# A change to a kernel

A Trainium2 kernel in raw Bass. Each change is traced through the code before it is run; then its result is given, and at the end why.

## The inputs

From the reference program:

~~~python
kernel_name = 'mk_prb_d1_jaxref_r8_591e25'
~~~

The reference program's inputs, by name, type and shape:

~~~text
L0_attn_x: float32 [8, 256, 128]
L0_attn_WQ: float32 [16, 8, 128]
L0_attn_WK: float32 [16, 8, 128]
L0_attn_WV: float32 [16, 8, 128]
L0_attn_WO: float32 [128, 128]
L0_attn_gamma: float32 [128]
L0_attn_beta: float32 [128]
L0_ffn_expert_tokens: float32 [8, 128]
L0_ffn_W1: float32 [8, 128, 512]
L0_ffn_b1: float32 [8, 512]
L0_ffn_W2: float32 [8, 512, 512]
L0_ffn_b2: float32 [8, 512]
L0_ffn_W3: float32 [8, 512, 128]
L0_ffn_b3: float32 [8, 128]
~~~

## The kernel

This version passes the check below. Parts that the changes do not touch are left out, as marked.

~~~python
import numpy as np
import concourse.bass as bass
from concourse import mybir
F32 = mybir.dt.float32
F32R = mybir.dt.float32r
BF16 = mybir.dt.bfloat16
F16 = mybir.dt.float16
I32 = mybir.dt.int32
U32 = mybir.dt.uint32
ALU = mybir.AluOpType
ACT = mybir.ActivationFunctionType
AX = mybir.AxisListType
NTOK, D, HID, NEXP = 2048, 128, 512, 8
NB, SEQ, NHEAD = 8, 256, 16
NPAIR, NONE = 16, 7
NT = 2 * NPAIR + NONE
NTP = 40
KINDS = "PPPPSPPSPPSPPSPPSPPSPPS"
NS = len(KINDS)
SLOTS, PLACE = [], []
for kind in KINDS:
    n, ones = len(PLACE), KINDS[:len(SLOTS)].count("S")
    if kind == "P":
        PLACE += [2 * (len(SLOTS) - ones), 2 * (len(SLOTS) - ones) + 1]
    else:
        PLACE.append(2 * NPAIR + ones)
    SLOTS.append(tuple(range(n, len(PLACE))))
# ... lines 28 to 34 stand in the diff
C_TAB = 512
C_P = 1536
C_IT = 1537
C_K = 1577
C_L = 1593
C_SP = 1657
C_SR = 1680
# ... lines 42 to 48 stand in the diff
W_A = 778
def constants():
    c = np.zeros((128, C_N), np.float32)
    p = np.arange(128)
    c[:, C_ID:C_ID + 128] = np.eye(128)
    c[:, C_MASK:C_MASK + 128] = p[None, :] >= p[:, None]
# ... lines 55 to 66 left out
    c[:, C_P] = p
    c[:, C_IT:C_IT + NTP] = np.arange(NTP)
    ends = np.array([PLACE[ts[-1]] for ts in SLOTS])
    c[:, C_SP:C_SP + NS] = ends
    c[:, C_SR:C_SR + NS] = NT - 1 - ends
    c[:, C_K:C_K + 16] = 128 * np.arange(16)
    e = np.arange(8)
# ... lines 74 to 79 stand in the diff
    b[:, B_TRI:B_TRI + 128] = p[:, None] < p[None, :]
    b[:, B_ONE:B_ONE + 128] = 1
    return c, b
def moe_retention_kernel(nc, x, wts, wa, w2, cf, cb, out):
    def at(name, cols, dt, off, parts=128):
        return nc.alloc_sbuf_tensor_at(name, [parts, cols], dt, offset=off)
    room, place = [16512], {}
    def sb(name, cols, dt=F32):
        place[name] = room[0]
        t_ = at(name, cols, dt, room[0])
        room[0] += (cols * (2 if dt in (BF16, F16) else 4) + 31) // 32 * 32
        assert room[0] <= 229368, name
        return t_
    w2h = [sb(f"w2h{i}", 2048, F32R) for i in range(3)]
    w2l = [sb(f"w2l{i}", 2048, F32R) for i in range(3)]
    raw = [at(f"raw{i}", 2048, F32, place[f"w2l{i}"]) for i in range(3)]
    was = [sb(f"wa{i}", W_N) for i in range(5)]
    xg = [sb(f"xg{i}", 128) for i in range(8)]
    xf = [sb(f"xf{i}", 256) for i in range(2)]
    g1 = sb("g1", 1024)
    h1h = [sb(f"h1h{i}", 1024, F32R) for i in range(2)]
    h1l = [sb(f"h1l{i}", 1024, F32R) for i in range(2)]
    h2 = [sb(f"h2{i}", 1024) for i in range(2)]
    g2 = sb("g2", 512)
    ys = [sb(f"ys{i}", 128) for i in range(8)]
    ident = sb("ident", 128)
# ... lines 106 to 123 stand in the diff
    o = [place["h20"] + 2560]
    def scratch(name, cols, dt=F32):
        t_ = at(name, cols, dt, o[0])
        o[0] += (cols * (2 if dt in (BF16, F16) else 4) + 31) // 32 * 32
        return t_
    prod = scratch("prod", 256)
    past = scratch("past", 7 * NS)
    assert o[0] <= place["g2"]
    o[0] = place["g1"]
    sc, s0, s1, eq, cm = (scratch(n, 128) for n in ("sc", "s0", "s1", "eq", "cm"))
    pick = scratch("pick", 256)
    assert o[0] <= place["h1h0"]
    o[0] = place["g2"]
    mx = scratch("mx", 16)
# ... lines 138 to 142 left out
    tbg, exb, sel = scratch("tbg", NTP), scratch("exb", NS), scratch("sel", NS)
    tbe = scratch("tbe", NTP)
    assert o[0] <= place["ys0"]
    ps = [nc.alloc_psum_tensor(f"ps{i}", [128, 512], F32) for i in range(8)]
# ... lines 147 to 154 left out
    tok = small[:, C_T - C_P:C_T - C_P + 16]
    wgt = small[:, C_W - C_P:C_W - C_P + 8]
    own = small[:, C_B - C_P:C_B - C_P + 4]
    b_io, b_tri, b_one = (cbs[:, 128 * i:128 * i + 128] for i in range(3))
    S = nc.alloc_semaphore
    V, A, G, T, P = nc.vector, nc.scalar, nc.gpsimd, nc.tensor, nc.sync
    r3 = lambda ap, a, b: ap.rearrange("p (a b) -> p a b", a=a, b=b)
# ... lines 162 to 178 stand in the diff
    mvv = mv[:].rearrange("p (t k) -> p t k", k=2)
    psd = ps[3][:, 256:392]
    xt = x.rearrange("(t p) d -> p t d", p=128)
    xv = xn[:].rearrange("p (t d) -> p t d", d=128)
    ov = out.rearrange("(b c p) d -> b p c d", p=128, c=2)
    first = lambda i: SLOTS[i][0]
    last = lambda i: SLOTS[i][-1]
# ... lines 186 to 200 stand in the diff
        if i and len(SLOTS[i - 1]) == 1:
# ... lines 202 to 209 stand in the diff
    big = {u: n for n, u in enumerate(order)}
    ring = lambda u: ps[RING[big[u] % 5]]
    def emptied(u):
        kind, t = u
        if kind == "sc":
            return ev_sem(t)
        if kind == "xt":
            return a_xf, t + 1
        if kind == "l1":
            return a_g1, t + 1
# ... lines 220 to 236 stand in the diff
            adds.append(("s", i - 2))
        adds += [("y", f // STEPS - 2) for f in steps_of[i] if f % STEPS == 0 and 2 <= f // STEPS < NB + 2]
    adds += [("s", NS - 2), ("s", NS - 1)]
    added, total = {}, 0
    for u in adds:
# ... lines 242 to 248 stand in the diff
            if i >= 5:
                P.wait_ge(v_ys, last(i - 5) + 1)
            P.dma_start(r3(was[i % 5][:], 4, W_N // 4),
                        wa[bass.ds(e, 1)].rearrange("e p (c k) -> (e p) c k", c=4)).then_inc(d_wa[i % 5], 16)
        def load_second(i):
            e = nc.sync.value_load(exi[0:1, i:i + 1], min_val=0, max_val=NEXP - 1)
            if i >= 3:
                P.wait_ge(t_l2, last(i - 3) + 1)
            P.dma_start(r3(raw[i % 3][:], 4, 512),
# ... lines 258 to 272 stand in the diff
        load_small(2)
        P.wait_ge(d_xn, 16)
        P.wait_ge(a_ev, unit["x", 3] + 1)
        load_second(2)
        for i in range(NS - 3):
# ... lines 278 to 307 stand in the diff
                A.wait_ge(t_qk, 8 * (b - 1))
            for m in range(4):
                e = A.activation(r3(qx[b % 2][:], 2, 512)[:, :, 128 * m:128 * m + 128],
                                 r3(qk[:, 512 * b:512 * b + 256], 2, 128), ACT.Copy, scale=own[:, m:m + 1])
            e.then_inc(a_qx, 1)
        def half_b3(i):
# ... lines 314 to 324 stand in the diff
            else:
                A.wait_ge(g_vz, 2)
                A.wait_ge(a_ev, all_units)
            for c in range(2):
                e = A.copy(vm[c][:].rearrange("p (g m u) -> p g m u", g=4, m=4)[:, :, :, 0:8],
                           vsb[:, 256 * b + 128 * c:256 * b + 128 * c + 128].rearrange("p (g m u) -> p g m u", g=4, m=4))
            e.then_inc(a_vm, 1)
        def copy_kt(b):
# ... lines 333 to 335 left out
            A.copy(kt[:], ps[7][:, 256:384]).then_inc(a_kt, 1)
        def copy_rt(b):
            A.wait_ge(t_av, 8 * b + 8)
# ... lines 339 to 342 left out
            A.copy(rt[:], ps[7][:, 0:256]).then_inc(a_rt, 1)
        def square(b):
# ... lines 345 to 347 left out
            A.activation(sq[:], ps[6][:, 0:256], ACT.Square).then_inc(a_sq, 1)
        def affine(b):
            A.wait_ge(t_back, b + 1)
            A.activation(sq[:], ps[6][:, 256:512], ACT.Identity, bias=wt[:, W_G + 1:W_G + 2], scale=wt[:, W_G:W_G + 1]).then_inc(a_an, 1)
        def copy_y(b):
            A.wait_ge(t_y, b + 1)
            if b:
                A.wait_ge(d_s, added["y", b - 1][1])
            A.copy(ob[:], ps[6][:, 0:256]).then_inc(a_y, 1)
        def step(f):
            b, k = divmod(f, STEPS)
            before, here = 1 <= b <= NB, b < NB
            if k == 0:
                if before:
                    copy_rt(b - 1)
                if here:
                    copy_kt(b)
                    unpack_v(b)
            if k == 1 and before:
# ... lines 367 to 379 stand in the diff
            if i >= 3:
                A.wait_ge(t_l2, last(i - 3) + 1)
            A.copy(w2h[i % 3][:], raw[i % 3][:]).then_inc(a_w2h, 1)
        def copy_xf(i):
            n = wid(i)
# ... lines 385 to 387 left out
            A.copy(xf[i % 2][:, 0:n], ring(("xt", i))[:, 0:n]).then_inc(a_xf, 1)
        def gelu1(t):
            i = slot_of[t]
            n = wid(i)
            bank = ring(("l1", t))
# ... lines 393 to 395 left out
            A.wait_ge(d_wa[i % 5], 16 * (i // 5 + 1))
            half = t - first(i)
            for k in range(512 // n):
                c = 512 // n * half + k
                e = A.activation(g1[:, n * c:n * c + n], bank[:, n * k:n * k + n], ACT.Gelu,
                                 bias=was[i % 5][:, W_B1 + c:W_B1 + c + 1])
            e.then_inc(a_g1, 1)
        def h1_high(t):
# ... lines 404 to 408 left out
            A.copy(h1h[i % 2][:, cols], g1[:, cols]).then_inc(a_h1h, 1)
        def gelu2(t):
            i = slot_of[t]
            n = wid(i)
            if n == 128:
                A.wait_ge(t_hT, single[t] + 1)
                bank = ring(("t2", t))
            else:
                A.wait_ge(t_l2, t + 1)
                bank = ring(("l2", t))
            if i >= 2:
                A.wait_ge(t_l3, last(i - 2) + 1)
            half = t - first(i)
            for k in range(512 // n):
                c = 512 // n * half + k
                e = A.activation(h2[i % 2][:, n * c:n * c + n], bank[:, n * k:n * k + n], ACT.Gelu,
# ... lines 425 to 465 stand in the diff
                for t in SLOTS[i + 1]:
                    gelu1(t)
                    h1_high(t)
            if i and wid(i - 1) == 128:
                gelu2(last(i - 1))
            if i + 2 < NS:
                copy_xf(i + 2)
            for f in steps_of[i][:1]:
                step(f)
            if i + 1 < NS:
# ... lines 476 to 482 stand in the diff
        disp = [0]
        def dstep(ins):
            disp[0] += 1
            ins.then_inc(v_disp, 1)
# ... lines 487 to 506 stand in the diff
            chained()
            dstep(V.tensor_reduce(mx[:], eqv, AX.X, ALU.max))
            chained()
            dstep(V.tensor_tensor(pk[:, k], eqv, per_t(mx[:]), ALU.is_equal))
        def chosen():
            chained()
            dstep(V.tensor_tensor(msk[:], pick[:, 0:128], pick[:, 128:256], ALU.add))
        def positions():
            V.wait_ge(t_cnt, 1)
# ... lines 516 to 576 left out
        def tile_rows(j):
            bt3 = r3(bt[:, 16 * NTP * j:16 * NTP * (j + 1)], 16, NTP)
            if j == 0:
                V.wait_ge(v_disp, D_DST)
            V.tensor_tensor(bt3, iot.unsqueeze(1).to_broadcast([128, 16, NTP]),
                            dtf[:, 16 * j:16 * j + 16].unsqueeze(2).to_broadcast([128, 16, NTP]),
                            ALU.is_equal).then_inc(v_bt, 1)
            V.wait_ge(v_bt, 2 * j + 1)
            V.tensor_tensor(bt3, bt3, tok.unsqueeze(2).to_broadcast([128, 16, NTP]), ALU.mult).then_inc(v_bt, 1)
        def one_hots(q):
            V.wait_ge(v_disp, D_DST)
            V.tensor_tensor(r3(oh[q][:], 8, 128), b_io.unsqueeze(1).to_broadcast([128, 8, 128]),
                            dpf[:, 8 * q:8 * q + 8].unsqueeze(2).to_broadcast([128, 8, 128]),
                            ALU.is_equal).then_inc(v_oh, 1)
# ... lines 591 to 599 stand in the diff
            for t in range(4 * g, 4 * g + 4):
                e = V.bn_stats(st[:, 6 * t:6 * t + 6], xn[:, 128 * t:128 * t + 128])
            e.then_inc(v_bn, 1)
            V.wait_ge(v_bn, g + 1)
# ... lines 604 to 619 stand in the diff
            V.wait_ge(d_tab, 16)
            V.tensor_tensor(qk[:, w], qk[:, w], tab[:, 0:512], ALU.mult).then_inc(v_t, 1)
            V.tensor_tensor(qs[:, w], qs[:, w], tab[:, 512:1024], ALU.mult).then_inc(v_t, 1)
            V.wait_ge(v_t, 2 * b + 2)
            V.tensor_tensor(qk[:, w], qk[:, w], qs[:, w], ALU.add).then_inc(v_rot, 1)
        def evac(n):
            V.wait_ge(t_qk, n + 1)
            if n >= 4:
                V.wait_ge(t_av, n - 3)
            V.wait_ge(d_cs, 16)
            V.tensor_tensor(r3(pt[n % 4][:], 4, 128), r3(ring(("sc", n))[:], 4, 128),
                            cmask.unsqueeze(1).to_broadcast([128, 4, 128]), ALU.mult).then_inc(v_p, 1)
        def mask_s(b):
# ... lines 633 to 635 left out
            V.tensor_tensor(smt[:], ps[7][:, 384:512], cblk, ALU.mult).then_inc(v_smt, 1)
        def norm(b):
            V.wait_ge(a_sq, b + 1)
            if b:
                V.wait_ge(v_rn, b)
            V.tensor_reduce(vr[:], r3(sq[:], 32, 8), AX.X, ALU.add).then_inc(v_gn, 1)
            V.wait_ge(v_gn, GN * b + 1)
            V.tensor_scalar(hv[:], vr[:], -0.0625, -0.5e-5, ALU.mult, ALU.add).then_inc(v_gn, 1)
            V.tensor_scalar(vr[:], vr[:], 0.125, 1e-5, ALU.mult, ALU.add).then_inc(v_gn, 1)
# ... lines 645 to 647 left out
            V.tensor_scalar(yn[:].bitcast(I32), tn[:].bitcast(I32), -1, 1597463007, ALU.mult, ALU.add).then_inc(v_gn, 1)
            for k in range(3):
                V.wait_ge(v_gn, GN * b + 3 * k + 5)
                V.tensor_tensor(tn[:], yn[:], yn[:], ALU.mult).then_inc(v_gn, 1)
                V.wait_ge(v_gn, GN * b + 3 * k + 6)
                V.tensor_tensor(tn[:], tn[:], hv[:], ALU.mult).then_inc(v_gn, 1)
                V.wait_ge(v_gn, GN * b + 3 * k + 7)
                V.scalar_tensor_tensor(yn[:], tn[:], 1.5, yn[:], ALU.add, ALU.mult).then_inc(v_gn, 1)
# ... lines 656 to 658 left out
            V.tensor_tensor(r3(rn[:], 32, 8), r3(ps[6][:, 0:256], 32, 8), yn[:].unsqueeze(2).to_broadcast([128, 32, 8]),
                            ALU.mult).then_inc(v_rn, 1)
        def step(f):
            b, k = divmod(f, STEPS)
            if k == 1 and b < NB:
# ... lines 664 to 672 stand in the diff
        def h1_low(t):
            i = slot_of[t]
            cols = slice(512 * (t - first(i)), 512 * (t - first(i)) + 512)
            V.wait_ge(a_h1h, t + 1)
            if i >= 2:
                V.wait_ge(t_l2, last(i - 2) + 1)
            V.tensor_tensor(h1l[i % 2][:, cols], g1[:, cols], h1h[i % 2][:, cols], ALU.subtract).then_inc(v_h1l, 1)
        def w2_low(i, half):
            cols = slice(1024 * half, 1024 * half + 1024)
            V.wait_ge(a_w2h, i + 1)
            V.tensor_tensor(w2l[i % 3][:, cols], raw[i % 3][:, cols], w2h[i % 3][:, cols].bitcast(F32),
                            ALU.subtract).then_inc(v_w2l, 1)
        def copy_g2(t):
# ... lines 686 to 688 left out
            V.tensor_copy(g2[:], ring(("l2", t))[:]).then_inc(v_g2, 1)
        def out3(t):
            i = slot_of[t]
            V.wait_ge(t_l3, last(i) + 1)
            if t >= 8:
                V.wait_ge(d_s, added["s", slot_of[t - 8]][1])
            half = 128 * (t - first(i))
            V.wait_ge(a_b3, i + 1)
# ... lines 697 to 716 stand in the diff
        tile_rows(0)
        one_hots(0)
        one_hots(1)
# ... lines 720 to 735 stand in the diff
                    out3(t)
            if i and wid(i - 1) == 128:
                copy_g2(last(i - 1))
            lows = SLOTS[i + 1] if i + 1 < NS else ()
            for t in lows[:1]:
                h1_low(t)
            for f in steps_of[i][:1]:
# ... lines 743 to 745 left out
            if i + 1 < NS:
                w2_low(i + 1, 0)
            for f in steps_of[i][1:]:
                step(f)
            if i + 1 < NS:
                w2_low(i + 1, 1)
        for t in SLOTS[NS - 2]:
            out3(t)
# ... lines 754 to 764 stand in the diff
            c = PLACE[t]
            G.indirect_dma_start(xg[t % 8][:], None, xnd,
                                 bass.IndirectOffsetOnAxis(ap=gidx[:, c:c + 1], axis=0)).then_inc(d_g[t % 8], 16)
        def scatter(i):
            for t in SLOTS[i]:
                c = PLACE[t]
                G.wait_ge(v_ys, t + 1)
                if added["s", i][0]:
                    G.wait_ge(d_s, added["s", i][0])
                else:
                    G.wait_ge(d_out, 16)
                G.indirect_dma_start(out, bass.IndirectOffsetOnAxis(ap=sidx[:, c:c + 1], axis=0), ys[t % 8][:], None,
                                     bounds_check=NTOK - 1, oob_is_err=False, compute_op=ALU.add).then_inc(d_s, 16)
        def add_y(b):
            G.wait_ge(a_y, b + 1)
            if added["y", b][0]:
                G.wait_ge(d_s, added["y", b][0])
            else:
                G.wait_ge(d_out, 16)
            G.dma_start(ov[b], ob[:].rearrange("p (c d) -> p c d", c=2), accum_op=ALU.add).then_inc(d_s, 16)
        def step(f):
            b, k = divmod(f, STEPS)
            if k == 0 and 2 <= b < NB + 2:
# ... lines 788 to 799 stand in the diff
            for f in steps_of[i][:1]:
                step(f)
            if i + 4 < NS:
                for t in SLOTS[i + 4]:
                    gather(t)
            for f in steps_of[i][1:]:
                step(f)
        scatter(NS - 2)
        scatter(NS - 1)
        G.wait_ge(d_s, total)
    def tensor():
        def empty_bank(u):
# ... lines 812 to 837 stand in the diff
            bank = empty_bank(("v", j))
            for k in range(4):
                e = mm(bank[:, 128 * k:128 * k + 128], xnt[:, 512 * j + 128 * k:512 * j + 128 * k + 128],
                       wt[:, W_V:W_V + 128])
            e.then_inc(t_u, 1)
        def count_slots():
            mv3 = r3(msk[:], 16, 8)
            T.wait_ge(v_disp, D_MSK)
            T.wait_ge(v_cb, 1)
            mm(psd[:, 0:128], b_tri, msk[:], True, False)
            for t in range(16):
                e = mm(r3(psd[:, 8 * (t + 1):136], 16 - t, 8), b_one, mv3[:, t:t + 1, :].to_broadcast([128, 16 - t, 8]),
                       False, t == 15)
            e.then_inc(t_cnt, 1)
        def place_tokens(q):
            T.wait_ge(v_bt, 2 if q < 2 else 4)
            T.wait_ge(v_oh, q + 1)
            for i in range(8 * q, 8 * q + 8):
                e = mm(psd[:, 0:NTP], oh[q][:, 128 * (i % 8):128 * (i % 8) + 128], bt[:, NTP * i:NTP * i + NTP], i == 0,
                       i == 31)
            if q == 3:
# ... lines 859 to 866 stand in the diff
            mm(ps[7][:, 384:512], kt[:], vsb[:, 256 * b:256 * b + 128]).then_inc(t_s, 1)
        def score(b, c):
            T.wait_ge(a_qx, b + 1)
            k0 = 512 * b + 256 + 128 * c
            for g in range(4):
                bank = free_bank(("sc", 8 * b + 4 * c + g))
                rows = slice(32 * g, 32 * g + 32)
                mm(bank[:], qk[rows, k0:k0 + 128], qx[b % 2][rows, 512 * c:512 * c + 512]).then_inc(t_qk, 1)
        def cross(b):
            T.wait_ge(v_smt, b + 1)
            mm(ps[7][:, 128:256], smt[:], qk[:, 512 * b + 128:512 * b + 256], True, False).then_inc(t_cross, 1)
        def av(b, c):
            T.wait_ge(a_vm, b + 1)
            if b and c == 0:
                T.wait_ge(a_rt, b)
            for m in range(4):
# ... lines 883 to 889 stand in the diff
                    if m == 3:
                        e.then_inc(t_av, 1)
        def centre(b):
            T.wait_ge(a_rt, b + 1)
            if b:
                T.wait_ge(a_y, b)
# ... lines 896 to 903 left out
        def w_out(b):
            T.wait_ge(a_an, b + 1)
# ... lines 906 to 908 left out
        def step(f):
            b, k = divmod(f, STEPS)
            before, here = 1 <= b <= NB, b < NB
            if k == 0:
                if here:
                    k_trans(b)
                    score(b, 0)
                if 2 <= b < NB + 2:
                    w_out(b - 2)
            elif k == 1:
                if here:
                    av(b, 0)
                    s_mat(b)
                if before:
                    centre(b - 1)
            elif k == 2 and here:
                score(b, 1)
            elif k == 3:
                if here:
                    cross(b)
                    av(b, 1)
                if before:
                    back(b - 1)
        def free_bank(u):
            n = big[u]
            if n >= 5:
# ... lines 935 to 940 stand in the diff
                half = 128 * (t - first(i))
                T.transpose(bank[:, half:half + 128], xg[t % 8][:], ident[:]).then_inc(t_gT, 1)
        def layer1(t):
            i = slot_of[t]
            n = wid(i)
            T.wait_ge(a_xf, i + 1)
            T.wait_ge(d_wa[i % 5], 16 * (i // 5 + 1))
            bank = free_bank(("l1", t))
# ... lines 949 to 952 left out
        def layer2(t):
# ... lines 954 to 957 left out
            bank = free_bank(("l2", t))
# ... lines 959 to 975 left out
        def trans2(t):
            T.wait_ge(v_g2, single[t] + 1)
            bank = free_bank(("t2", t))
# ... lines 979 to 981 left out
        def layer3(t):
# ... lines 983 to 985 left out
            if i == 0:
                T.wait_ge(v_disp, D_ALL)
            if i:
                T.wait_ge(v_ys, last(i - 1) + 1)
            half = 128 * (t - first(i))
            for c in range(4):
                e = mm(ps[3][:, half:half + 128], h2[i % 2][:, n * c + half:n * c + half + 128],
# ... lines 993 to 1023 stand in the diff
                    layer1(t)
            if i and wid(i - 1) == 128:
# ... lines 1026 to 1033 stand in the diff
                for t in SLOTS[i - 1]:
                    layer3(t)
        trans2(NT - 1)
        layer3(NT - 1)
    with nc.Block() as block:
        @block.sync
        def _(eng):
            sync()
        @block.scalar
        def _(eng):
            scalar()
        @block.vector
        def _(eng):
            vector()
        @block.gpsimd
        def _(eng):
            gpsimd()
        @block.tensor
        def _(eng):
            tensor()
def kernel(**inputs):
# ... lines 1055 to 1057 left out
    cf, cb = constants()
# ... lines 1059 to 1080 left out
~~~

## The check

Each version is built for the chip and then run in the instruction-level simulator with its race detector on. The run must end, and the outputs must be finite and agree with the reference within bounds. A version can fail by a data race, a semaphore race, a deadlock, NaN or inf, wrong values, a read of memory that it has not written, or a refusal by the build. The simulator fills memory that was never written with NaN and refuses most reads of bytes that still belong to an earlier tile. The race detector takes semaphore waits and drains, with what follows from them, as order. Queue order serves between TensorE's matmuls and transposes, except in the row-tile case below; on another engine it does not order a compute instruction's write after an earlier compute instruction's read, whatever the distance. It also counts as data races, when nothing orders them, two engines on one PSUM bank and 32-partition quadrant, reads included; two matmuls from different row tiles of one tiling mode into one bank and quadrant; and two Pool instructions in which different Q7 cores both read or both write the same 16 partitions, the cores being counted from each operand's start partition. A wait on an engine's compute instruction covers its earlier compute instructions. Most reads of SBUF or PSUM bytes last written under another tensor's name are refused, padding included.

## Change 1, to the kernel above

~~~diff
--- before.py
+++ after.py
@@ -28,7 +28,6 @@
 W_1, W_B1, W_B2, W_3, W_B3 = 0, 512, 516, 520, 1032
 W_N = 1160
 STEPS = 4
-EARLY = 5
 RING = (0, 1, 2, 4, 5)
 GN = 14
 C_ID, C_MASK, C_BLK, C_CEN = 0, 128, 256, 384
@@ -42,7 +41,8 @@
 C_W = 1703
 C_T = 1711
 C_B = 1727
-C_N = 1731
+C_CM = 1731
+C_N = 1859
 B_IO, B_TRI, B_ONE = 0, 128, 256
 B_N = 384
 W_Q, W_K, W_V, W_O, W_QS, W_KS, W_E, W_G = 0, 128, 256, 384, 512, 640, 768, 776
@@ -74,6 +74,7 @@
     c[:, C_L:C_L + 64] = (e[None, :] < e[:, None]).reshape(1, 64)
     c[:, C_T:C_T + 16] = 128 * np.arange(16)[None, :] + p[:, None] + 1
     c[:, C_W:C_W + 8] = 8 - e[None, :]
+    c[:, C_CM:C_CM + 128] = np.eye(128) - 1.0 / 128
     c[:, C_B:C_B + 4] = (p[:, None] // 8) % 4 == np.arange(4)[None, :]
     b = np.zeros((128, B_N), np.float32)
     b[:, B_IO:B_IO + 128] = p[None, :]
@@ -106,18 +107,20 @@
     gidx, sidx = sb("gidx", NTP, U32), sb("sidx", NTP, U32)
     ex, exi = sb("ex", NS), sb("exi", NS, I32)
     cs, tab, wt = sb("cs", 384), sb("tab", 1024), sb("wt", W_A)
-    small, cbs = sb("small", C_N - C_P), sb("cbs", B_N, F16)
+    small, cbs = sb("small", C_CM - C_P), sb("cbs", B_N, F16)
     vsb = sb("vsb", 2048)
     qk, qs = sb("qk", 4096), sb("qs", 4096)
     qx = [sb(f"qx{i}", 1024) for i in range(2)]
     pt = [sb(f"pt{i}", 512) for i in range(4)]
     vm = [sb(f"vm{i}", 640) for i in range(2)]
-    kt, smt = sb("kt", 128), sb("smt", 128)
+    kt, smt, ec = sb("kt", 128), sb("smt", 128), sb("ec", 8)
     rt, sq, rn, ob = sb("rt", 256), sb("sq", 256), sb("rn", 256), sb("ob", 256)
     vr, hv, yn, tn = (sb(n, 32) for n in ("vr", "hv", "yn", "tn"))
     mv, st, rstd, nb, eps = sb("mv", 32), sb("st", 96), sb("rstd", 16), sb("nb", 16), sb("eps", 2)
     xn = at("xn", 2048, F32, place["w2l2"])
     cbf = at("cbf", B_N, F32, place["w2l1"])
+    xrt = at("xrt", 2048, F32, place["w2h0"])
+    cen = at("cen", 128, F32, place["w2h1"])
     xnt = at("xnt", 2048, F32, place["h1l0"])
     oh = [at(f"oh{i}", 1024, F16, place["h1h0"] + 2048 * i) for i in range(4)]
     bt = at("bt", 32 * NTP, F16, place["h20"])
@@ -162,17 +165,17 @@
     mm = lambda o_, l, r, s=True, p=True: T.matmul(o_, l, r, start=s, stop=p, skip_group_check=True)
     d_x, d_g, d_w2, d_wa = ([S(f"d_{n}{i}") for i in range(k)] for n, k in
                             (("x", 4), ("g", 8), ("w2", 3), ("wa", 5)))
-    d_small, d_id, d_wt, d_tab, d_cs, d_cb, d_xn, d_out, d_s = (
-        S(f"d_{n}") for n in ("small", "id", "wt", "tab", "cs", "cb", "xn", "out", "s"))
-    v_bn, v_mv, v_rs, v_nb, v_xn, v_cb, v_disp, v_bt, v_oh = (
-        S(f"v_{n}") for n in ("bn", "mv", "rs", "nb", "xn", "cb", "disp", "bt", "oh"))
+    d_small, d_id, d_we, d_cen, d_wt, d_tab, d_cs, d_cb, d_xn, d_out, d_s = (
+        S(f"d_{n}") for n in ("small", "id", "we", "cen", "wt", "tab", "cs", "cb", "xn", "out", "s"))
+    v_ec, v_bn, v_mv, v_rs, v_nb, v_xn, v_cb, v_disp, v_bt, v_oh = (
+        S(f"v_{n}") for n in ("ec", "bn", "mv", "rs", "nb", "xn", "cb", "disp", "bt", "oh"))
     v_t, v_rot, v_p, v_smt, v_gn, v_rn = (S(f"v_{n}") for n in ("t", "rot", "p", "smt", "gn", "rn"))
     v_h1l, v_w2l, v_g2, v_ys = (S(f"v_{n}") for n in ("h1l", "w2l", "g2", "ys"))
-    a_sd, a_xn, a_ev, a_qx, a_p, a_kt, a_vm, a_rt, a_sq, a_an, a_y = (
-        S(f"a_{n}") for n in ("sd", "xn", "ev", "qx", "p", "kt", "vm", "rt", "sq", "an", "y"))
+    a_sd, a_xn, a_ev, a_qx, a_kt, a_vm, a_rt, a_sq, a_an, a_y = (
+        S(f"a_{n}") for n in ("sd", "xn", "ev", "qx", "kt", "vm", "rt", "sq", "an", "y"))
     a_xf, a_g1, a_h1h, a_h2, a_w2h, a_b3 = (S(f"a_{n}") for n in ("xf", "g1", "h1h", "h2", "w2h", "b3"))
-    g_vz, g_p = (S(f"g_{n}") for n in ("vz", "p"))
-    t_u, t_sc, t_cnt, t_tb = (S(f"t_{n}") for n in ("u", "sc", "cnt", "tb"))
+    g_vz = S("g_vz")
+    t_ec, t_u, t_sc, t_cnt, t_tb = (S(f"t_{n}") for n in ("ec", "u", "sc", "cnt", "tb"))
     t_kt, t_s, t_qk, t_av, t_cross, t_cen, t_back, t_y = (
         S(f"t_{n}") for n in ("kt", "s", "qk", "av", "cross", "cen", "back", "y"))
     t_gT, t_l1, t_l2, t_hT, t_l3 = (S(f"t_{n}") for n in ("gT", "l1", "l2", "hT", "l3"))
@@ -186,15 +189,13 @@
     wid = lambda i: 128 * len(SLOTS[i])
     single = {ts[0]: j for j, ts in enumerate(ts for ts in SLOTS if len(ts) == 1)}
     slot_of = {t: i for i, ts in enumerate(SLOTS) for t in ts}
-    steps_of, f = {}, EARLY
-    for i in range(NS):
-        n = 2 if len(SLOTS[i]) == 2 else 0
-        steps_of[i] = list(range(f, f + n))
-        f += n
+    TWO = [i for i in range(1, NS) if len(SLOTS[i]) == 2 or i in (4, 7, 10, 13, 16)]
+    steps_of = {i: [0] if i == 0 else [2 * TWO.index(i) + 1, 2 * TWO.index(i) + 2] if i in TWO else [] for i in range(NS)}
+    parts = lambda i: (steps_of[i][:1], steps_of[i][1:]) if len(SLOTS[i]) == 2 else (steps_of[i],)
     def scored(f):
         b, k = divmod(f, STEPS)
         return [("sc", 8 * b + 2 * k + g) for g in range(4)] if b < NB and k in (0, 2) else []
-    order = scored(0) + scored(2) + [("xt", 0)] + [("l1", t) for t in SLOTS[0]] + [("xt", 1)] + scored(4)
+    order = [("xt", 0)] + [("l1", t) for t in SLOTS[0]] + [("xt", 1)]
     for i in range(NS):
         if i + 1 < NS:
             order += [("l1", t) for t in SLOTS[i + 1]]
@@ -202,8 +203,8 @@
             order.append(("t2", SLOTS[i - 1][0]))
         if i + 2 < NS:
             order.append(("xt", i + 2))
-        for h, t in enumerate(SLOTS[i]):
-            for f in steps_of[i][h:h + 1]:
+        for t, fs in zip(SLOTS[i], parts(i)):
+            for f in fs:
                 order += scored(f)
             order.append(("l2", t))
     order.append(("t2", SLOTS[NS - 1][0]))
@@ -220,17 +221,14 @@
         if kind == "l2" and len(SLOTS[slot_of[t]]) == 1:
             return v_g2, single[t] + 1
         return a_h2, t + 1
-    UNITS = [("x", j) for j in range(4)]
-    for j in range(4):
-        UNITS += [("q", j), ("qs", j), ("k", j), ("ks", j), ("v", j)]
+    UNITS = [("r", 0), ("r", 1), ("r", 2), ("r", 3), ("x", 0), ("q", 0), ("qs", 0), ("x", 1), ("k", 0), ("ks", 0),
+             ("v", 0), ("x", 2), ("q", 1), ("qs", 1), ("k", 1), ("ks", 1), ("v", 1), ("x", 3), ("q", 2), ("qs", 2),
+             ("k", 2), ("ks", 2), ("v", 2), ("q", 3), ("qs", 3), ("k", 3), ("ks", 3), ("v", 3)]
     unit = {u: n for n, u in enumerate(UNITS)}
     UBANK = (0, 1, 2, 4, 5, 6, 7)
     ubank = lambda u: ps[UBANK[unit[u] % 7]]
     all_units = len(UNITS)
-    by_act = lambda n: n < 4
-    upto = lambda n, act: sum(by_act(m) == act for m in range(n + 1))
-    p_sem = lambda n: (g_p if by_act(n) else v_p, upto(n, by_act(n)))
-    ev_sem = lambda n: (a_p if by_act(n) else v_p, upto(n, by_act(n)))
+    ev_sem = lambda n: (v_p, n + 1)
     adds = []
     for i in range(NS):
         if i >= 2:
@@ -242,7 +240,7 @@
         n = 16 * len(SLOTS[u[1]]) if u[0] == "s" else 16
         added[u] = (total, total + n)
         total += n
-    D_MSK, D_DST, D_EXP, D_ALL = 13, 34, 44, 48
+    D_MSK, D_DST, D_EXP, D_IDX, D_ALL = 12, 33, 43, 45, 47
     def sync():
         def load_small(i):
             e = nc.sync.value_load(exi[0:1, i:i + 1], min_val=0, max_val=NEXP - 1)
@@ -258,15 +256,18 @@
                         w2[bass.ds(e, 1)].rearrange("e (c p) k -> p (e c) k", p=128)).then_inc(d_w2[i % 3], 16)
         for i in range(4):
             P.dma_start(xv[:, 4 * i:4 * i + 4, :], xt[:, 4 * i:4 * i + 4, :]).then_inc(d_x[i], 16)
-        P.dma_start(small[:], cf[:, C_P:C_N]).then_inc(d_small, 16)
+        P.dma_start(small[:], cf[:, C_P:C_CM]).then_inc(d_small, 16)
         P.dma_start(cbf[:], cb).then_inc(d_cb, 16)
+        P.dma_start(wt[:, 0:W_E], wts[:, 0:W_E]).then_inc(d_wt, 16)
         P.dma_start(tab[:], cf[:, C_TAB:C_TAB + 1024]).then_inc(d_tab, 16)
         P.dma_start(cs[:], cf[:, 128:512]).then_inc(d_cs, 16)
-        P.wait_ge(v_xn, 8)
-        P.wait_ge(a_xn, 8)
+        P.wait_ge(v_xn, 2)
+        P.wait_ge(a_xn, 14)
         P.dma_start(xnd.rearrange("(t p) d -> p t d", p=128), xv).then_inc(d_xn, 16)
         P.dma_start(out, x).then_inc(d_out, 16)
         P.wait_ge(v_disp, D_EXP)
+        load_small(0)
+        load_second(0)
         load_small(1)
         P.wait_ge(v_cb, 1)
         load_second(1)
@@ -278,30 +279,25 @@
             load_small(i + 3)
             load_second(i + 3)
     def scalar():
-        def sqrt_x(g):
-            A.wait_ge(v_mv, g + 1)
-            A.activation(rstd[:, 4 * g:4 * g + 4], mvv[:, 4 * g:4 * g + 4, 1], ACT.Sqrt, bias=eps[:, 0:1]).then_inc(a_sd, 1)
-        def norm_x(g):
-            A.wait_ge(v_nb, g + 1)
-            for t in (4 * g + 1, 4 * g + 3):
-                c = slice(128 * t, 128 * t + 128)
-                A.activation(xn[:, c], xn[:, c], ACT.Identity, bias=nb[:, t:t + 1],
-                             scale=rstd[:, t:t + 1]).then_inc(a_xn, 1)
+        def sqrt_x(h):
+            A.wait_ge(v_mv, 2 * h + 2)
+            A.activation(rstd[:, 8 * h:8 * h + 8], mvv[:, 8 * h:8 * h + 8, 1], ACT.Sqrt, bias=eps[:, 0:1]).then_inc(a_sd, 1)
+        def norm_x(t):
+            if t % 8 == 1 or t == 4:
+                A.wait_ge(v_nb, t // 8 + 1)
+            if t % 4 == 0 or t == 1:
+                A.wait_ge(t_u, unit["r", t // 4] + 1)
+            c = slice(128 * t, 128 * t + 128)
+            A.activation(xn[:, c], xn[:, c], ACT.Identity, bias=nb[:, t:t + 1], scale=rstd[:, t:t + 1]).then_inc(a_xn, 1)
         def empty(u):
             kind, j = u
             A.wait_ge(t_u, unit[u] + 1)
-            if kind in ("x", "v"):
-                A.copy((xnt if kind == "x" else vsb)[:, 512 * j:512 * j + 512], ubank(u)[:]).then_inc(a_ev, 1)
+            if kind in ("r", "x", "v"):
+                A.copy({"r": xrt, "x": xnt, "v": vsb}[kind][:, 512 * j:512 * j + 512], ubank(u)[:]).then_inc(a_ev, 1)
             else:
                 held = (qk if len(kind) == 1 else qs)[:, 1024 * j:1024 * j + 1024]
                 n = 0 if kind[0] == "q" else 256
                 A.copy(r3(held, 2, 512)[:, :, n:n + 256], r3(ubank(u)[:], 2, 256)).then_inc(a_ev, 1)
-        def load_first():
-            e = nc.scalar.value_load(exi[0:1, 0:1], min_val=0, max_val=NEXP - 1)
-            A.dma_start(r3(was[0][:], 4, W_N // 4),
-                        wa[bass.ds(e, 1)].rearrange("e p (c k) -> (e p) c k", c=4)).then_inc(d_wa[0], 16)
-            A.dma_start(r3(raw[0][:], 4, 512),
-                        w2[bass.ds(e, 1)].rearrange("e (c p) k -> p (e c) k", p=128)).then_inc(d_w2[0], 16)
         def spread_q(b):
             A.wait_ge(v_rot, b + 1)
             if b >= 2:
@@ -314,11 +310,6 @@
             A.wait_ge(d_wa[i % 5], 16 * (i // 5 + 1))
             b3 = was[i % 5][:, W_B3:W_B3 + 128]
             A.activation(b3, b3, ACT.Copy, scale=0.5).then_inc(a_b3, 1)
-        def evac(n):
-            A.wait_ge(t_qk, n + 1)
-            if n >= 4:
-                A.wait_ge(t_av, n - 3)
-            A.copy(pt[n % 4][:], ring(("sc", n))[:]).then_inc(a_p, 1)
         def unpack_v(b):
             if b:
                 A.wait_ge(t_av, 8 * b)
@@ -367,13 +358,9 @@
                 square(b - 1)
             if k == 3 and before:
                 affine(b - 1)
-            if k in (0, 2) and here:
-                for n in range(8 * b + 2 * k, 8 * b + 2 * k + 4):
-                    if by_act(n):
-                        evac(n)
             if k == 0 and 2 <= b < NB + 2:
                 copy_y(b - 2)
-            if k == 3 and 2 <= b + 1 < NB:
+            if k == 3 and b + 1 < NB:
                 spread_q(b + 1)
         def w2_high(i):
             A.wait_ge(d_w2[i % 3], 16 * (i // 3 + 1))
@@ -425,41 +412,36 @@
                                  bias=was[i % 5][:, W_B2 + c:W_B2 + c + 1])
             e.then_inc(a_h2, 1)
         A.dma_start(ident[:], cf[:, 0:128]).then_inc(d_id, 16)
-        A.dma_start(wt[:], wts).then_inc(d_wt, 16)
+        A.dma_start(wt[:, W_E:W_A], wts[:, W_E:W_A]).then_inc(d_we, 16)
+        A.dma_start(cen[:], cf[:, C_CM:C_N]).then_inc(d_cen, 16)
+        empty(("r", 0))
+        empty(("r", 1))
         sqrt_x(0)
-        norm_x(0)
+        empty(("r", 2))
+        for t in (1, 3):
+            norm_x(t)
+        empty(("r", 3))
         sqrt_x(1)
+        for t in range(4, 8):
+            norm_x(t)
         empty(("x", 0))
-        norm_x(1)
-        sqrt_x(2)
-        empty(("x", 1))
-        norm_x(2)
-        sqrt_x(3)
-        norm_x(3)
-        empty(("x", 2))
-        empty(("x", 3))
+        for t in range(8, 12):
+            norm_x(t)
+        for u in (("q", 0), ("qs", 0), ("x", 1)):
+            empty(u)
+        for t in range(12, 16):
+            norm_x(t)
         A.activation(eps[:, 1:2], eps[:, 0:1], ACT.Gelu)
-        for u in UNITS[4:9]:
+        for u in UNITS[8:]:
             empty(u)
-        for u in UNITS[9:14]:
-            empty(u)
-        spread_q(0)
-        for u in UNITS[14:]:
-            empty(u)
-        A.wait_ge(v_disp, D_EXP)
-        load_first()
-        step(0)
-        step(1)
+        w2_high(0)
         copy_xf(0)
-        spread_q(1)
         half_b3(0)
         for t in SLOTS[0]:
             gelu1(t)
             h1_high(t)
-        w2_high(0)
+        spread_q(0)
         copy_xf(1)
-        step(3)
-        step(4)
         for i in range(NS):
             if i + 1 < NS:
                 half_b3(i + 1)
@@ -476,7 +458,9 @@
                 w2_high(i + 1)
             if wid(i) == 256:
                 gelu2(first(i))
-                step(steps_of[i][1])
+            for f in steps_of[i][1:]:
+                step(f)
+            if wid(i) == 256:
                 gelu2(last(i))
         gelu2(NT - 1)
     def vector():
@@ -487,20 +471,21 @@
         def chained():
             V.wait_ge(v_disp, disp[0])
         scv, eqv, s0v, s1v = (r3(a[:], 16, 8) for a in (sc, eq, s0, s1))
+        pd3 = r3(psd[:, 0:128], 16, 8)
         pk = pick[:].rearrange("p (k t e) -> p k t e", k=2, t=16)
         per_t = lambda a: a.unsqueeze(2).to_broadcast([128, 16, 8])
         per_e = lambda a: a.unsqueeze(1).to_broadcast([128, 16, 8])
         def best(k):
             if k == 0:
                 V.wait_ge(t_sc, 1)
-                dstep(V.tensor_copy(sc[:], psd[:, 0:128]))
+                dstep(V.tensor_reduce(mx[:], pd3, AX.X, ALU.max))
             else:
                 chained()
-                dstep(V.scalar_tensor_tensor(sc[:], pick[:, 0:128], -3.0e38, sc[:], ALU.mult, ALU.add))
-            chained()
-            dstep(V.tensor_reduce(mx[:], scv, AX.X, ALU.max))
-            chained()
-            dstep(V.tensor_tensor(eqv, scv, per_t(mx[:]), ALU.is_equal))
+                dstep(V.scalar_tensor_tensor(sc[:], pick[:, 0:128], -3.0e38, psd[:, 0:128], ALU.mult, ALU.add))
+                chained()
+                dstep(V.tensor_reduce(mx[:], scv, AX.X, ALU.max))
+            chained()
+            dstep(V.tensor_tensor(eqv, pd3 if k == 0 else scv, per_t(mx[:]), ALU.is_equal))
             V.wait_ge(d_small, 16)
             chained()
             dstep(V.tensor_tensor(eqv, eqv, per_e(wgt), ALU.mult))
@@ -591,9 +576,10 @@
         def index_lists():
             V.wait_ge(t_tb, 1)
             dstep(V.tensor_scalar(tbg[:], psd[:, 0:NTP], -1.0, 0.0, ALU.add, ALU.max))
+            chained()
+            dstep(V.tensor_copy(gidx[:], tbg[:]))
             dstep(V.tensor_scalar(tbe[:], psd[:, 0:NTP], 0.0, 4096.0, ALU.is_equal, ALU.mult))
             chained()
-            dstep(V.tensor_copy(gidx[:], tbg[:]))
             dstep(V.tensor_tensor(sidx[:], tbe[:], tbg[:], ALU.add))
         def stats(g):
             V.wait_ge(d_x[g], 16)
@@ -604,16 +590,17 @@
             for t in range(4 * g, 4 * g + 4):
                 e = V.bn_aggr(mv[:, 2 * t:2 * t + 2], st[:, 6 * t:6 * t + 6])
             e.then_inc(v_mv, 1)
-        def normalise(g):
-            gs = slice(4 * g, 4 * g + 4)
-            V.wait_ge(a_sd, g + 1)
-            V.reciprocal(rstd[:, gs], rstd[:, gs]).then_inc(v_rs, 1)
-            V.wait_ge(v_rs, g + 1)
-            V.scalar_tensor_tensor(nb[:, gs], mvv[:, gs, 0], -1.0, rstd[:, gs], ALU.mult, ALU.mult).then_inc(v_nb, 1)
-            for t in (4 * g, 4 * g + 2):
-                c = slice(128 * t, 128 * t + 128)
-                V.tensor_scalar(xn[:, c], xn[:, c], mv[:, 2 * t:2 * t + 1], rstd[:, t:t + 1], ALU.subtract,
-                                ALU.mult).then_inc(v_xn, 1)
+        def scales(h):
+            hs = slice(8 * h, 8 * h + 8)
+            V.wait_ge(a_sd, h + 1)
+            V.reciprocal(rstd[:, hs], rstd[:, hs]).then_inc(v_rs, 1)
+            V.wait_ge(v_rs, h + 1)
+            V.scalar_tensor_tensor(nb[:, hs], mvv[:, hs, 0], -1.0, rstd[:, hs], ALU.mult, ALU.mult).then_inc(v_nb, 1)
+        def norm_x(t):
+            V.wait_ge(t_u, unit["r", t // 4] + 1)
+            c = slice(128 * t, 128 * t + 128)
+            V.tensor_scalar(xn[:, c], xn[:, c], mv[:, 2 * t:2 * t + 1], rstd[:, t:t + 1], ALU.subtract,
+                            ALU.mult).then_inc(v_xn, 1)
         def rotate(b):
             w = slice(512 * b, 512 * b + 512)
             V.wait_ge(a_ev, unit["ks", b // 2] + 1)
@@ -664,9 +651,8 @@
                 mask_s(b)
             if k in (0, 2) and b < NB:
                 for n in range(8 * b + 2 * k, 8 * b + 2 * k + 4):
-                    if not by_act(n):
-                        evac(n)
-            if k == 1 and 2 <= b + 1 < NB:
+                    evac(n)
+            if k == 1 and b + 1 < NB:
                 rotate(b + 1)
             if k == 2 and 1 <= b <= NB:
                 norm(b - 1)
@@ -697,20 +683,21 @@
             V.scalar_tensor_tensor(ys[t % 8][:], ps[3][:, half:half + 128], 0.5, was[i % 5][:, W_B3:W_B3 + 128], ALU.mult,
                                    ALU.add).then_inc(v_ys, 1)
         V.memset(eps[:], 1e-5)
+        V.wait_ge(t_ec, 1)
+        V.tensor_copy(ec[:], ps[7][:, 0:8]).then_inc(v_ec, 1)
         stats(0)
         stats(1)
-        normalise(0)
         stats(2)
-        normalise(1)
+        scales(0)
         stats(3)
-        normalise(2)
-        normalise(3)
+        norm_x(0)
+        norm_x(2)
+        scales(1)
         V.wait_ge(d_cb, 16)
         V.tensor_copy(cbs[:], cbf[:]).then_inc(v_cb, 1)
         best(0)
         best(1)
         chosen()
-        rotate(0)
         positions()
         slots_of_tokens()
         expert_of_slot()
@@ -720,16 +707,12 @@
         tile_rows(1)
         one_hots(2)
         one_hots(3)
-        rotate(1)
         index_lists()
-        step(1)
-        step(2)
+        rotate(0)
+        w2_low(0, 0)
+        w2_low(0, 1)
         for t in SLOTS[0]:
             h1_low(t)
-        w2_low(0, 0)
-        w2_low(0, 1)
-        step(3)
-        step(4)
         for i in range(NS):
             if i >= 2:
                 for t in SLOTS[i - 2]:
@@ -754,11 +737,6 @@
         copy_g2(NT - 1)
         out3(NT - 1)
     def gpsimd():
-        def causal(n):
-            G.wait_ge(*ev_sem(n))
-            p = r3(pt[n % 4][:], 4, 128)
-            G.affine_select(out=p, in_=p, compare_op=ALU.is_ge, fill=0.0, base=0, pattern=[[0, 4], [1, 128]],
-                            channel_multiplier=-1).then_inc(g_p, 1)
         def gather(t):
             if t >= 8:
                 G.wait_ge(t_gT, t - 7)
@@ -788,12 +766,11 @@
                 add_y(b - 2)
         for c in range(2):
             G.memset(vm[c][:], 0.0).then_inc(g_vz, 1)
-        for n in range(4):
-            causal(n)
-        G.wait_ge(v_disp, D_ALL)
+        G.wait_ge(v_disp, D_IDX)
         G.wait_ge(d_xn, 16)
         for t in range(8):
             gather(t)
+        G.wait_ge(v_disp, D_ALL)
         for i in range(NS):
             if i >= 2:
                 scatter(i - 2)
@@ -812,26 +789,41 @@
             if unit[u] >= 7:
                 T.wait_ge(a_ev, unit[u] - 6)
             return ubank(u)
-        def transpose_x(g):
+        def keep_running(n):
+            mm(ps[7][:, 0:n], vm[0][:, 0:128], vm[0][:, 0:n])
+        def centre_experts():
+            T.wait_ge(d_we, 16)
+            T.wait_ge(d_cen, 16)
+            mm(ps[7][:, 0:8], cen[:], wt[:, W_E:W_E + 8]).then_inc(t_ec, 1)
+        def transpose_raw(g):
             if g == 0:
                 T.wait_ge(d_id, 16)
+            bank = empty_bank(("r", g))
+            T.wait_ge(d_x[g], 16)
+            for t in range(4 * g, 4 * g + 4):
+                e = T.transpose(bank[:, 128 * (t % 4):128 * (t % 4) + 128], xn[:, 128 * t:128 * t + 128], ident[:])
+            e.then_inc(t_u, 1)
+        def transpose_x(g):
             bank = empty_bank(("x", g))
-            T.wait_ge(v_xn, 2 * g + 2)
-            T.wait_ge(a_xn, 2 * g + 2)
+            if g == 0:
+                T.wait_ge(v_xn, 2)
+            T.wait_ge(a_xn, 4 * g + 2)
             for t in range(4 * g, 4 * g + 4):
                 e = T.transpose(bank[:, 128 * (t % 4):128 * (t % 4) + 128], xn[:, 128 * t:128 * t + 128], ident[:])
             e.then_inc(t_u, 1)
         def expert_scores(g):
-            T.wait_ge(a_ev, unit["x", g] + 1)
+            T.wait_ge(a_ev, unit["r", g] + 1)
             if g == 0:
-                T.wait_ge(d_wt, 16)
+                T.wait_ge(v_ec, 1)
             for t in range(4 * g, 4 * g + 4):
-                e = mm(psd[:, 8 * t:8 * t + 8], xnt[:, 128 * t:128 * t + 128], wt[:, W_E:W_E + 8])
+                e = mm(psd[:, 8 * t:8 * t + 8], xrt[:, 128 * t:128 * t + 128], ec[:])
             if g == 3:
                 e.then_inc(t_sc, 1)
         def project(kind, j):
             bank = empty_bank((kind, j))
             T.wait_ge(a_ev, unit["x", j] + 1)
+            if kind == "q" and j == 0:
+                T.wait_ge(d_wt, 16)
             w = {"q": W_Q, "qs": W_QS, "k": W_K, "ks": W_KS}[kind]
             mm(bank[:], wt[:, w:w + 128], xnt[:, 512 * j:512 * j + 512]).then_inc(t_u, 1)
         def project_v(j):
@@ -859,8 +851,6 @@
                 e.then_inc(t_tb, 1)
         def k_trans(b):
             T.wait_ge(v_rot, b + 1)
-            if b == 0:
-                T.wait_ge(a_ev, all_units)
             T.transpose(ps[7][:, 256:384], qk[:, 512 * b + 256:512 * b + 384], ident[:]).then_inc(t_kt, 1)
         def s_mat(b):
             T.wait_ge(a_kt, b + 1)
@@ -883,7 +873,7 @@
                 for g in range(4):
                     n = 8 * b + 4 * c + g
                     if m == 0:
-                        T.wait_ge(*p_sem(n))
+                        T.wait_ge(*ev_sem(n))
                     e = mm(ps[7][32 * g:32 * g + 32, 128 * c:128 * c + 128],
                            vm[c][:, 160 * g + 32 * m:160 * g + 32 * m + 32],
                            pt[n % 4][:, 128 * m:128 * m + 128], c == 0 and m == 0, m == 3)
@@ -935,6 +925,8 @@
                 T.wait_ge(*emptied(order[n - 5]))
             return ring(u)
         def trans_x(i):
+            if i == 0:
+                T.wait_ge(a_ev, all_units)
             bank = free_bank(("xt", i))
             for t in SLOTS[i]:
                 T.wait_ge(d_g[t % 8], 16 * (t // 8 + 1))
@@ -993,31 +985,52 @@
                        was[i % 5][:, W_3 + 128 * c:W_3 + 128 * c + 128], c == 0, c == 3)
             e.then_inc(t_l3, 1)
         T.wait_ge(g_vz, 1)
-        for _ in range(5):
-            mm(ps[7][:], vm[0][:, 0:128], vm[0][:, 0:512])
+        keep_running(512)
+        keep_running(512)
+        centre_experts()
+        transpose_raw(0)
+        T.wait_ge(v_ec, 1)
+        keep_running(256)
+        keep_running(256)
+        transpose_raw(1)
+        keep_running(256)
+        expert_scores(0)
+        transpose_raw(2)
+        expert_scores(1)
+        transpose_raw(3)
+        expert_scores(2)
+        keep_running(256)
+        expert_scores(3)
         transpose_x(0)
-        for g in range(4):
-            if g < 3:
-                transpose_x(g + 1)
-            expert_scores(g)
-        for j in range(4):
-            for kind in ("q", "qs", "k", "ks"):
-                project(kind, j)
-            project_v(j)
-            if j == 0:
-                count_slots()
-        T.wait_ge(d_cs, 16)
-        step(0)
-        for q in range(4):
-            place_tokens(q)
-        step(1)
-        step(2)
+        keep_running(256)
+        project("q", 0)
+        project("qs", 0)
+        transpose_x(1)
+        count_slots()
+        project("k", 0)
+        project("ks", 0)
+        project_v(0)
+        transpose_x(2)
+        for kind in ("q", "qs", "k", "ks"):
+            project(kind, 1)
+        project_v(1)
+        transpose_x(3)
+        for kind in ("q", "qs", "k", "ks"):
+            project(kind, 2)
+        project_v(2)
+        place_tokens(0)
+        place_tokens(1)
+        project("q", 3)
+        project("qs", 3)
+        place_tokens(2)
+        place_tokens(3)
+        project("k", 3)
+        project("ks", 3)
+        project_v(3)
         trans_x(0)
         for t in SLOTS[0]:
             layer1(t)
         trans_x(1)
-        step(3)
-        step(4)
         for i in range(NS):
             if i + 1 < NS:
                 for t in SLOTS[i + 1]:
@@ -1026,8 +1039,8 @@
                 trans2(last(i - 1))
             if i + 2 < NS:
                 trans_x(i + 2)
-            for h, t in enumerate(SLOTS[i]):
-                for f in steps_of[i][h:h + 1]:
+            for t, fs in zip(SLOTS[i], parts(i)):
+                for f in fs:
                     step(f)
                 layer2(t)
             if i:
~~~

### Trace

1. The hunks in order.
 - Constants: `EARLY` dropped, `C_CM`/`C_N` = 1731/1859, an `eye - 1/128` block.
 - Buffers: `small` ends at `C_CM`, `ec` (8 columns) added, `xrt` over w2h0, `cen` over w2h1.
 - Semaphores: `d_we`, `d_cen`, `v_ec`, `t_ec` added; `a_p`, `g_p` gone.
 - Schedule: `steps_of`, `parts`, `order`, `UNITS` (28 units, "r" added), and `ev_sem` on `v_p` only.
 - `D_*` counts: one lower, `D_IDX` new.
 - Sync: `wt` split, loads of slot 0 moved here, `xnd` store waits `v_xn` 2 and `a_xn` 14.
 - Scalar: sqrt in halves, `norm_x(t)` for 14 tiles, "r" evacuations.
 - Vector: `best` reads PSUM, `scales(h)`, `norm_x` for tiles 0 and 2, `ec` copy, all evacuations.
 - GpSimd: `causal` removed, gathers at `D_IDX`.
 - Tensor: raw transposes, centred expert weights, filler matmuls, `d_cs` wait removed.

2. New layouts. `xrt` has 2048 fp32 = 8192 bytes, exactly w2h0; `cen` takes 512 bytes of w2h1. `w2_high(0)` and `w2_high(1)` overwrite them on Scalar after `empty` of all units; those waits on `t_u` follow the `expert_scores` and `centre_experts` matmuls on TensorE. The overwrite is ordered. `small` spans C_P to C_CM, and C_T, C_W, C_B all lie below 1731.

3. Expert weights. `mm(ps[7][:, 0:8], cen[:], wt[:, W_E:W_E + 8])` waits `d_we` and `d_cen`. `cen` is symmetric, so it centres the weights. Vector copies to `ec` after `t_ec`, and TensorE waits `v_ec` before the next `keep_running` into bank 7. Do the fillers hit a live unit in bank 7? Unit 6 is `("qs", 0)`, the first in ps[7]; the last filler precedes `project("q", 0)`. Closed. Raw scores differ from normalised ones by a positive factor per token, so the top two stay, rounding aside. The filler reads `vm[0]`, zeroed under `g_vz`.

4. Dispatch counts. `best(0)` now issues 5 steps (reduce, equal, mult, reduce, equal) and `best(1)` 6; `chosen` makes 12 = `D_MSK`. The unseen stretch adds the same 21 and 10: 33, 43. Then tbg 44, gidx 45 = `D_IDX`, tbe 46, sidx 47 = `D_ALL`. Gathers need gidx only; scatters follow `G.wait_ge(v_disp, D_ALL)`. `psd` stays unwritten until `count_slots` waits `D_MSK`, and each Vector instruction has a single PSUM tensor input.

5. Removed `T.wait_ge(d_cs, 16)`: does any TensorE read of `cs` lose its order? `centre` waits `a_rt`, which follows `t_av`, which follows `v_p`; `evac` waits `d_cs` before incrementing `v_p`. That chain carries it. `wt[:, 0:W_E]` is first read by `project("q", 0)`, which waits `d_wt`; the affine columns sit in the `d_we` part, reached through `t_ec`.

6. The in-place normalisation of xn. Raw transposes read xn; Vector waits `unit["r", 0]` for tiles 0 and 2. Scalar waits `t_u` at t = 1, 4, 8, 12, covering r0 to r3. The Vector stats reads are covered by `sqrt_x(1)` waiting `v_mv` 4. `a_xn` runs 2 after tiles 1 and 3, then 6, 10, 14, which matches `4 * g + 2` and the sync wait of 14. xn itself is ordered.

7. The scales that normalisation reads. Scalar's line is `if t % 8 == 1 or t == 4: A.wait_ge(v_nb, t // 8 + 1)`. By hand: t = 1 waits 1; t = 3 none; t = 4 waits 1; t = 5, 6, 7 none; t = 8 gives 8 % 8 = 0, so no wait; t = 9 waits 2; 10 to 15 none further. `norm_x(8)` reads `nb[:, 8:9]` and `rstd[:, 8:9]`. These belong to half 1: `scales(1)` on Vector rewrites `rstd[:, 8:16]` by reciprocal and writes `nb[:, 8:16]`, raising `v_nb` to 2. Tile 8 comes before tile 9 in `range(8, 12)`.

8. Could another wait order `scales(1)` before tile 8? On Scalar, between `sqrt_x(1)` and `norm_x(8)` stand tiles 4 to 7 (`v_nb` 1, r1), `empty(("x", 0))` and r2. The x0 unit is raised by `transpose_x(0)`, which waits `v_xn` 2 and `a_xn` 2. Vector's order is `norm_x(0)`, `norm_x(2)`, `scales(1)`, so `v_xn` 2 precedes `scales(1)`. The other Vector signals TensorE has met by then are `v_ec` 1 and nothing from `v_nb`; `count_slots`, with its `D_MSK` wait, is issued after x1, and x1 is emptied after tile 11. Neither route reaches `scales(1)`. The Trainium skill's overview says the engines run in parallel and synchronise only through semaphores, so the Vector writes of `rstd` and `nb` and the Scalar read for tile 8 are unordered.

9. What the timing would show. `scales(1)` itself follows `sqrt_x(1)` through `a_sd` 2, and Scalar spends four tiles plus an evacuation before tile 8, so Vector probably finishes first and values may well be right. Should Vector lag, nb column 8 would be unwritten. The race detector judges by order and needs no such lag.

10. The rest, briefly. Evacuations on Vector run n = 0, 1, 2, … in order, so `ev_sem` = n + 1 fits. `trans_x(0)` waits all units evacuated before the ring banks are reused. `load_second(2)` still waits `d_xn` and x3 before overwriting xn.

11. Weighing: the one fault found is the missing `v_nb` 2 wait for tile 8, absent on every schedule; a read of unwritten nb is only possible under an unlikely lag. The forecast is a data race report on `rstd`/`nb` between Vector and Scalar.

Verdict before the run: it fails with a data race (chance of passing: 4 in 100).

### Result

The version failed with a data race.

~~~text
RaceCondition: Single-core race (core 0)
READ(nb_124) without proper synchronization with prior op WRITE(nb_124) which is DVE instruction #40, but this READ is only synchronized with DVE instructions through #38.
Prior Instruction I-1858 : DVE TensorScalarPtr wait:S[v_rs]>=2 out=[dt.float32@nb_124_set+8:[[16, 128], [1, 8]]] in=[dt.float32@mv_121_set+16:[[32, 128], [2, 8]], -1, dt.float32@rstd_123_set+8:[[16, 128], [1, 8]]] op0=AluOpType.mult reverse0=False op1=AluOpType.mult reverse1=False apply_transpose=False is_tensor_scalar_addr=False is_scalar_tensor_tensor=True is_tensor_tensor_scan=False negate_second_output=False  update:S[v_nb]++1
Current Instruction I-894 : ACT Activation wait:S[t_u]>=3 out=[dt.float32@xn_126_set+1024:[[2048, 128], [1, 128]]] in=[dt.float32@xn_126_set+1024:[[2048, 128], [1, 128]], dt.float32@nb_124_set+8:[[16, 128], [1, 1]], dt.float32@rstd_123_set+8:[[16, 128], [1, 1]], 0] func=ActivationFunctionType.Identity  update:S[a_xn]++1
~~~

## Trying a fix

Step 7 found this fault. ACT's I-894 writes `xn` at +1024 and reads `nb` and `rstd` at +8: it is `norm_x(8)`, whose own wait is `t_u` 3. DVE's I-1858, instruction #40, is the `nb` write of `scales(1)`; order reached only #38. Tile 8 therefore needs `v_nb` 2.

~~~diff
--- before.py
+++ after.py
@@ -284,5 +284,5 @@
             A.activation(rstd[:, 8 * h:8 * h + 8], mvv[:, 8 * h:8 * h + 8, 1], ACT.Sqrt, bias=eps[:, 0:1]).then_inc(a_sd, 1)
         def norm_x(t):
-            if t % 8 == 1 or t == 4:
+            if t in (1, 8):
                 A.wait_ge(v_nb, t // 8 + 1)
             if t % 4 == 0 or t == 1:
~~~

Scalar visits tile 1 first of half 0 and tile 8 first of half 1, so the waits become `v_nb` 1 and 2 before any read of the half, and later tiles inherit them. No deadlock arises: `scales(1)` needs `a_sd` 2, raised before tile 4, and Vector's tiles 0 and 2 need only the first raw transpose. No count or buffer changes. A later fault in the new schedule or a left-out line remains possible. Chance of passing: 86 in 100.

The patched version passed the check.

The pass bears out the cause, and the patch cures the fault under the check; the patched version was not run on a chip. The patch adds one needed wait, `v_nb` 2 at t = 8, and drops two that add nothing: 1 at t = 4 and 2 at t = 9. It gives up only tile 8's freedom to start before `scales(1)` ends.

## Why change 1 failed

The rule that decides is the one that step 8 takes from the Trainium skill's overview: engines synchronise only through semaphores; the same page calls unsynchronised concurrent access to the same memory a real hazard. Before the change `norm_x(g)` began with `A.wait_ge(v_nb, g + 1)`, so each group's first read followed its scales. A chip could read `nb` unset and `rstd` not yet inverted; not run.

The trace in hindsight. The forecast was right. Step 7 decided it by running the guard through t = 8, and step 8 closed the alternative routes; the message's #38 agrees with the limit found there, `v_xn` 2. Step 6 is false in one place: "The Vector stats reads are covered by `sqrt_x(1)` waiting `v_mv` 4". Tiles 1 and 3 are normalised before `sqrt_x(1)`; `sqrt_x(0)`, waiting `v_mv` 2, covers them, so the order still holds. Step 5 rests partly on left-out lines, since TensorE's reads of `cs` in `centre` are not printed. Step 9's "Vector probably finishes first" is, for a chip, a guess that no run shows; in the failed run the message gives Vector's write as the prior one. The patched version's pass settles, for the check, the doubts closed in steps 2 to 6 and 10.

To carry over. When a loop is regrouped so that a wait fires only for some indices, run the guard at the first index visited in each group and confirm that its wait, or another chain of order, precedes the first access to that group's data.
